# A change to a kernel

A Trainium2 kernel in Tile for eight cores. Each change is traced through the code before it is run; then its result is given, and at the end why.

## The inputs

From the reference program:

~~~python
kernel_name = 'mk_adj_preln_d4_adj_128_13c5c0'
~~~

The reference program's inputs, by name, type and shape, before any split over the cores:

~~~text
x: bfloat16 [32, 512, 128]
adj: bfloat16 [512, 512]
L0_gnn_others_weight: bfloat16 [128, 128]
L0_gnn_self_weight: bfloat16 [128, 128]
L0_gnn_att_weight: bfloat16 [256, 1]
L1_gnn_Wp: bfloat16 [128, 128]
L1_gnn_bp: bfloat16 [128]
L1_gnn_a_src: bfloat16 [128]
L1_gnn_a_dst: bfloat16 [128]
L1_gnn_gat_g: bfloat16 [128]
L1_gnn_gat_b: bfloat16 [128]
L1_gnn_eps: bfloat16 [1]
L1_gnn_W1: bfloat16 [128, 128]
L1_gnn_b1: bfloat16 [128]
L1_gnn_mlp_g: bfloat16 [128]
L1_gnn_mlp_b: bfloat16 [128]
L1_gnn_W2: bfloat16 [128, 128]
L1_gnn_b2: bfloat16 [128]
L2_gnn_W: bfloat16 [128, 128]
L2_gnn_a: bfloat16 [256, 1]
L2_gnn_bias: bfloat16 [128]
L3_gnn_W: bfloat16 [2, 128, 128]
L3_gnn_e: bfloat16 [1, 256]
L3_gnn_bias: bfloat16 [128]
~~~

## The kernel

This version passes the check below. Parts that the changes do not touch are left out, as marked.

~~~python
import concourse.bass as bass
from concourse import mybir
from concourse.libnrt import PhysicalAddress, get_dma_mask_from_physical, logical_to_physical_core_id
ACT = mybir.ActivationFunctionType
OP = mybir.AluOpType
BF = mybir.dt.bfloat16
F32 = mybir.dt.float32
NB = 4
CL = 28.0
WARM = 0
def input_shard_spec():
    return {"x": (("core_a", "core_b", "hbm"), None, None)}
def kernel(tc, ins, outs):
    nc = tc.nc
    V, S, G, PE, SP = nc.vector, nc.scalar, nc.gpsimd, nc.tensor, nc.sync
    ins = {k: v[tuple(slice(None) for _ in v.shape)] for k, v in ins.items()}
    out = outs[0][:, :, :]
    with (
        tc.sbuf_pool(name="cst", bufs=1) as cst,
        tc.sbuf_pool(name="big", bufs=1) as big,
        tc.sbuf_pool(name="wk", bufs=1) as wk,
        tc.psum_pool(name="pbg", bufs=2) as pbg,
    ):
        cur = [0]
        def ps(name):
            return pbg.tile([128, 4, 128], F32, name=name, tag=f"pb{cur[0]}")
        def pt(name):
            return pbg.tile([128, 4, 128], BF, name=name, tag=f"pb{cur[0]}")
        def sm(name):
            return pbg.tile([128, 128], F32, name=name, tag=f"pb{cur[0]}")
        def tmp(shape, dt, name, tag):
            return wk.tile(shape, dt, name=name, tag=tag[1:] if tag[0] == "@" else f"{tag}_{cur[0]}")
        S.preload_act_table_set("natural_log_exp_and_others")
        ones = cst.tile([128, 128], BF, name="ones")
        G.memset(ones[:], 1.0)
        idn = cst.tile([128, 128], BF, name="idn")
        G.affine_select(out=idn[:], in_=ones[:], pattern=[[-1, 128]], compare_op=OP.is_equal, fill=0.0, base=0, channel_multiplier=1)
        col = lambda n: ins[n].rearrange("(o u) -> o u", u=1)
        row = lambda n: ins[n].rearrange("(u f) -> u f", u=1)
        X = [big.tile([128, 4, 128], BF, name=f"x{b}") for b in range(NB)]
        def load_x(b):
            SP.dma_start(out=X[b][:].rearrange("p (a c) f -> p a (c f)", a=2),
                         in_=ins["x"][b].rearrange("(a p c) f -> p a (c f)", a=2, c=2))
        av = cst.tile([128, 6], BF, name="av")
        adj = big.tile([128, 4, 512], BF, name="adj")
        wo, wp, wg, w1, wsf, w2 = (cst.tile([128, 128], BF, name=n) for n in ("wo", "wp", "wg", "w1", "wsf", "w2"))
        w3 = cst.tile([128, 2, 128], BF, name="w3")
        cols = cst.tile([128, 7], BF, name="cols")
        rw1 = cst.tile([1, 128], BF, name="rw1")
        rw3 = cst.tile([2, 128], BF, name="rw3")
        ecol = cst.tile([128, 3], BF, name="ecol")
        load_x(0)
        S.dma_start(out=wo[:], in_=ins["L0_gnn_others_weight"])
        S.dma_start(out=av[:, 0:2], in_=ins["L0_gnn_att_weight"].rearrange("(h o) u -> o (h u)", h=2))
        SP.dma_start(out=adj[:].rearrange("p (a c) j -> p a (c j)", a=2),
                     in_=ins["adj"].rearrange("(a p c) j -> p a (c j)", a=2, c=2))
        load_x(1)
        S.dma_start(out=wp[:], in_=ins["L1_gnn_Wp"])
        S.dma_start(out=wg[:], in_=ins["L2_gnn_W"])
        G.dma_start(out=av[:, 2:3], in_=col("L1_gnn_a_src"))
        G.dma_start(out=av[:, 3:4], in_=col("L1_gnn_a_dst"))
        G.dma_start(out=cols[:, 0:1], in_=col("L1_gnn_bp"))
        G.dma_start(out=av[:, 4:6], in_=ins["L2_gnn_a"].rearrange("(h o) u -> o (h u)", h=2))
        load_x(2)
        SP.dma_start(out=wsf[:], in_=ins["L0_gnn_self_weight"])
        load_x(3)
        SP.dma_start(out=w1[:], in_=ins["L1_gnn_W1"])
        for i, n in ((4, "L1_gnn_gat_g"), (5, "L1_gnn_gat_b"), (6, "L1_gnn_b1")):
            G.dma_start(out=cols[:, i:i + 1], in_=col(n))
        for i, n in ((1, "L1_gnn_mlp_g"), (2, "L1_gnn_mlp_b")):
            SP.dma_start(out=cols[:, i:i + 1], in_=col(n))
        SP.dma_start(out=cols[:, 3:4], in_=col("L1_gnn_eps").to_broadcast([128, 1]))
        bcol = cst.tile([128, 1], BF, name="bcol")
        SP.dma_start(out=bcol[:], in_=col("L2_gnn_bias"))
        SP.dma_start(out=w2[:], in_=ins["L1_gnn_W2"])
        SP.dma_start(out=rw1[:], in_=row("L1_gnn_b2"))
        SP.dma_start(out=ecol[:, 0:2], in_=ins["L3_gnn_e"].rearrange("u (h t) -> t (u h)", h=2))
        SP.dma_start(out=ecol[:, 2:3], in_=ins["L3_gnn_e"][0:1, 255:256].to_broadcast([128, 1]))
        SP.dma_start(out=w3[:], in_=ins["L3_gnn_W"].rearrange("k f g -> f k g"))
        V.memset(rw3[:], -1.0)
        SP.dma_start(out=rw3[0:1, :], in_=row("L3_gnn_bias"))
        epst = cst.tile([128, 1], F32, name="epst")
        V.memset(epst[:], 1e-5)
        tiny = cst.tile([128, 1], F32, name="tiny")
        V.memset(tiny[:], 1e-36)
        neg1 = cst.tile([128, 1], F32, name="neg1")
        V.memset(neg1[:], -1.0)
        ones5 = cst.tile([128, 512], BF, name="ones5")
        V.memset(ones5[:], 1.0)
        sel = cst.tile([128, 16], BF, name="sel")
        V.memset(sel[:], 0.0)
        cen = cst.tile([128, 128], BF, name="cen")
        V.tensor_scalar(cen[:], idn[:], -1.0 / 128, None, OP.add)
        def nat(tile3, t):
            a, c = t // 2, t % 2
            return tile3[:, 256 * a:256 * a + 256].rearrange("p (q c) -> p q c", c=2)[:, :, c]
        def ts(t):
            return slice(t * 128, t * 128 + 128)
        def flat(t):
            return t[:].rearrange("p a b -> p (a b)")
        MN = big.tile([128, 4, 512], BF, name="MN")
        MT = big.tile([128, 4, 512], BF, name="MT")
        A2 = big.tile([128, 4, 512], BF, name="A2")
        deg2 = cst.tile([128, 4], F32, name="deg2")
        we = cst.tile([128, 2, 4], BF, name="we")
        wpc = cst.tile([128, 128], BF, name="wpc")
        w1c = cst.tile([128, 128], BF, name="w1c")
        bd4 = cst.tile([4, 4, 128], BF, name="bd4")
        cf = cst.tile([128, 9], F32, name="cf")
        whi = cst.tile([128, 2, 3], BF, name="whi")
        wlo = cst.tile([128, 2, 3], BF, name="wlo")
        cadd = cst.tile([128, 3, 4], F32, name="cadd")
        def setup_scores0():
            pw = pt("pw0")
            PE.transpose(pw[:, 0, :], wo[:], idn[:])
            woT = cst.tile([128, 128], BF, name="woT")
# ... lines 117 to 119 left out
            wv = cst.tile([128, 3], F32, name="wv0")
            V.tensor_copy(out=wv[:, 1:3], in_=psw[:, 0:2])
            V.tensor_tensor(out=wv[:, 0:1], in0=wv[:, 1:2], in1=wv[:, 2:3], op=OP.add)
            h0 = cst.tile([128, 3], BF, name="h0")
            V.tensor_copy(out=h0[:], in_=wv[:])
            l0 = cst.tile([128, 3], BF, name="l0")
            V.tensor_tensor(out=l0[:], in0=wv[:], in1=h0[:], op=OP.subtract)
            for k, src in ((0, h0), (1, l0)):
                V.tensor_copy(out=we[:, :, k:k + 1], in_=src[:, 0:1].unsqueeze(1).to_broadcast([128, 2, 1]))
                V.tensor_copy(out=we[:, :, 2 + k], in_=src[:, 1:3])
        def setup_masks():
            V.tensor_scalar(MN[:], adj[:], 0.0, None, OP.is_gt)
            yield
            for kt in range(4):
                if kt:
                    yield
                pm = pt("pm")
                for it in range(4):
                    PE.transpose(pm[:, it, :], nat(MN[:, it, :], kt), idn[:])
                S.copy(out=MT[:, kt, :], in_=flat(pm))
            yield
            pd2 = sm("pd2")
            for kt in range(4):
                for it in (2, 3):
                    PE.matmul(pd2[:, kt:kt + 1], nat(MN[:, it, :], kt), ones[:, 0:1], start=(it == 2), stop=(it == 3))
            V.tensor_scalar(deg2[:], pd2[:, 0:4], 1e-5, None, OP.max)
        def setup_rest():
            wT = cst.tile([128, 3, 128], BF, name="wT")
            pw = pt("pw")
            for i, w in enumerate((wp, wg, w1)):
                PE.transpose(pw[:, i, :], w[:], idn[:])
            V.tensor_copy(out=wT[:], in_=pw[:, 0:3, :])
            bpb = cst.tile([128, 128], BF, name="bpb")
# ... lines 153 to 160 left out
            ws = cst.tile([128, 3, 3], F32, name="ws")
            pv3 = psw[:, 0:6].rearrange("p (g k) -> p g k", k=2)
            for k, (src, f) in enumerate(((0, -0.8), (1, 0.2), (1, 0.8))):
                V.tensor_scalar(ws[:, :, k], pv3[:, :, src], f, None, OP.mult)
            V.tensor_copy(out=whi[:], in_=ws[:, 0:2, :])
            V.tensor_tensor(out=wlo[:], in0=ws[:, 0:2, :], in1=whi[:], op=OP.subtract)
            V.tensor_copy(out=cadd[:], in_=ws[:, 2, :].unsqueeze(2).to_broadcast([128, 3, 4]))
            pc = ps("pcw")
            PE.matmul(pc[:, 0, :], wT[:, 0, :], cen[:], start=True, stop=True)
# ... lines 170 to 183 left out
        ef = cst.tile([128, 2], F32, name="ef")
        de = cst.tile([128, 2], F32, name="de")
        ecol32 = cst.tile([128, 1], F32, name="ecol32")
        chk = cst.tile([128, 8], F32, name="chk")
        def setup_ef():
            V.tensor_copy(out=ecol32[:], in_=ecol[:, 2:3])
            V.tensor_scalar(de[:], ecol[:, 0:2], ecol[:, 2:3], None, OP.subtract)
            V.tensor_scalar(ef[:], de[:], 40.0, -40.0, OP.min, OP.max)
            S.activation(ef[:], ef[:], ACT.Exp)
        dev = big.tile([128, 4, 512], BF, name="dev")
        def setup_checks():
            pd = sm("pdall")
            for g, f in enumerate((lambda k, t: MT[:, k, ts(t)], lambda k, t: nat(MN[:, k, :], t), lambda k, t: dev[:, k, ts(t)])):
                for t in range(4):
                    for k in range(4):
                        PE.matmul(pd[:, 8 * g + t:8 * g + t + 1], f(k, t), ones[:, 0:1], start=(k == 0), stop=(k == 3))
            V.tensor_reduce(out=chk[:, 0:2], in_=pd[:, 0:16].rearrange("p (g t) -> p g t", g=2)[:, :, 0:4], op=OP.min, axis=AX)
            V.tensor_reduce(out=chk[:, 2:3], in_=pd[:, 16:20], op=OP.max, axis=AX)
            V.tensor_reduce(out=chk[:, 3:4], in_=de[:], op=OP.max, axis=AX, apply_absolute_value=True)
            V.tensor_scalar(chk[:, 0:2], chk[:, 0:2], 0.5, None, OP.is_lt)
            V.tensor_scalar(chk[:, 2:3], chk[:, 2:3], 1e-12, None, OP.is_gt)
            V.tensor_scalar(chk[:, 3:4], chk[:, 3:4], 40.0, None, OP.is_gt)
        def flag():
            V.tensor_reduce(out=chk[:, 4:5], in_=SC[:].rearrange("p b k -> p (b k)"), op=OP.max, axis=AX, apply_absolute_value=True)
            V.tensor_reduce(out=chk[:, 5:6], in_=UV[:].rearrange("p b l k -> p (b l k)"), op=OP.max, axis=AX, apply_absolute_value=True)
            V.tensor_scalar(chk[:, 4:5], chk[:, 4:5], 60.0, None, OP.is_gt)
            V.tensor_scalar(chk[:, 5:6], chk[:, 5:6], 24.0, None, OP.is_gt)
            c16 = cst.tile([128, 1], BF, name="c16")
            V.tensor_reduce(out=c16[:], in_=chk[:, 0:6], op=OP.max, axis=AX)
            pf = sm("pflag")
            PE.matmul(pf[0:1, 0:1], c16[:], ones[:, 0:1], start=True, stop=True)
            fl = cst.tile([1, 1], mybir.dt.int32, name="fl")
            V.tensor_scalar(fl[:], pf[0:1, 0:1], 1.0, None, OP.min)
            return fl
        def setup_a2():
            G.tensor_copy(out=A2[:], in_=MT[:])
            for t in range(4):
                V.scalar_tensor_tensor(A2[:, t, ts(t)], idn[:], cf[:, 2:3], MT[:, t, ts(t)], OP.mult, OP.add)
        SC = big.tile([128, NB, 6], F32, name="SC")
        UV = big.tile([128, NB, 2, 12], F32, name="UV")
        def keep_warm(tile, n=1):
            if slow_now[0]:
                return
            for _ in range(n):
                PE.matmul(flat(tile), idn[:], flat(MT)[:, 0:512], start=True, stop=True)
        slow_now = [False]
        def spread(col, name):
            rb = ps(name)
            for t in range(4):
                PE.matmul(rb[:, t, :], col[:, t:t + 1].to_broadcast([128, 128]), idn[:], start=True, stop=True)
            return rb
        def square_sums(sq):
            ss = sm("ss")
            for t in range(4):
                PE.matmul(ss[:, t:t + 1], sq[:, ts(t)], ones[:, 0:1], start=True, stop=True)
            return ss
# ... lines 240 to 253 left out
        def inv_std(ss, eps):
            rs = tmp([128, 4], F32, name="rs", tag="rs")
            S.activation(rs[:], ss[:, 0:4], ACT.Ln, scale=1.0 / 128, bias=eps[:])
            rs16 = tmp([128, 4], BF, name="rs16", tag="rs16")
            S.activation(rs16[:], rs[:], ACT.Exp, scale=-0.5)
            return rs16
        AX = mybir.AxisListType.X
        FILL = 9e15
        def softmax_rows(sc, mask, name):
            pen = tmp([128, 512], F32, name="pen", tag="pen")
            dims = dict(a=2, c=2) if len(mask.shape) == 4 else None
            view = (lambda t: t[:].rearrange("p (a c q) -> p a c q", **dims)) if dims else (lambda t: t[:])
            V.tensor_scalar(view(pen), mask, FILL, -FILL, OP.mult, OP.add)
            V.tensor_tensor(out=view(sc), in0=view(sc), in1=mask, op=OP.mult)
# ... lines 268 to 275 left out
        def spread2(col, n, name):
            hi = tmp([128, 4], BF, name="hi", tag="hi")
            lo = tmp([128, 4], BF, name="lo", tag="lo")
            V.tensor_copy(out=hi[:, 0:n], in_=col)
            V.tensor_tensor(out=lo[:, 0:n], in0=col, in1=hi[:, 0:n], op=OP.subtract)
            rb = ps(name)
            for t in range(n):
                PE.matmul(rb[:, t, :], hi[:, t:t + 1].to_broadcast([128, 128]), idn[:], start=True, stop=False)
                PE.matmul(rb[:, t, :], lo[:, t:t + 1].to_broadcast([128, 128]), idn[:], start=False, stop=True)
            out_ = tmp([128, 4, 128], F32, name="spr", tag="spr")
            V.tensor_copy(out=out_[:], in_=rb[:])
            return out_
        def slow_layer0(XT, hT, sc0):
# ... lines 289 to 296 left out
            E = tmp([128, 4, 512], BF, name="E", tag="E")
# ... lines 298 to 315 left out
        def slow_attention(ph, uvr, rs, weighted):
# ... lines 317 to 319 left out
            hp = tmp([128, 4, 128], BF, name="hp", tag="hp")
            V.tensor_tensor(out=hp[:], in0=ph[:], in1=rs[:].unsqueeze(2).to_broadcast([128, 4, 128]), op=OP.mult)
            vB = spread2(uv2[:, 1, :], 4, "vB")
            E = tmp([128, 4, 512], BF, name="E", tag="E")
            qv = lambda t, it: t[:, it, :].rearrange("p (a q c) -> p a c q", a=2, c=2)
            for it in range(4):
                sc = tmp([128, 512], F32, name="sc", tag="sc")
# ... lines 327 to 329 left out
                W = tmp([128, 512], BF, name="W", tag="W")
# ... lines 331 to 343 left out
        def layer0(b, slow=False):
# ... lines 345 to 348 left out
            XT = tmp([128, 512], BF, name="XT", tag="XT")
            S.copy(out=XT[:], in_=flat(pT))
            yield
            xr, lv = yield from fstats(XT)
# ... lines 353 to 357 left out
            hT = tmp([128, 512], BF, name="hT", tag="hT")
            r4 = lambda t: t[:].rearrange("f (a c) p -> f a c p", a=2)
            marks[b] = V.tensor_tensor(out=hT[:].rearrange("f (a p c) -> f a c p", a=2, c=2), in0=r4(rb), in1=r4(xr), op=OP.mult).ins
            yield
# ... lines 362 to 392 left out
            z = tmp([128, 2, 4], F32, name="z", tag="z")
            qb = p32[:, 4:6].unsqueeze(1).to_broadcast([128, 2, 2])
            V.tensor_tensor(out=z[:, 0, :].rearrange("p (a c) -> p a c", a=2), in0=deg2[:].rearrange("p (a c) -> p a c", a=2),
                            in1=qb, op=OP.mult)
# ... lines 397 to 402 left out
            g2 = tmp([128, 4, 128], BF, name="g2", tag="g2")
            V.tensor_tensor(out=g1[:], in0=pho[:], in1=z[:, 0, :].unsqueeze(2).to_broadcast([128, 4, 128]), op=OP.mult)
            for t in range(4):
                S.activation(g2[:, t, :], pho[:, t, :], ACT.Copy, scale=z[:, 1, t:t + 1])
            yield
            pa = ps("pa")
            for h in range(2):
                for it in range(2):
                    for k in range(2):
                        PE.matmul(pa[:, 2 * h + it, :], MT[:, 2 * h + k, ts(it)], g1[:, 2 * h + k, :], start=(k == 0), stop=(k == 1))
            yield
            y0 = tmp([128, 2, 128], BF, name="y0", tag="y0")
            for it in range(2):
                S.activation(y0[:, it, :], pa[:, it, :], ACT.Copy, scale=p32[:, 2 * it:2 * it + 1])
            for it in range(2):
                V.scalar_tensor_tensor(y0[:, it, :], pa[:, 2 + it, :], p32[:, 2 * it + 1:2 * it + 2], y0[:, it, :], OP.mult, OP.add)
            yield
            px = ps("px")
# ... lines 421 to 429 left out
            x1 = tmp([128, 512], BF, name="x1", tag="x1")
            S.copy(out=x1[:], in_=flat(px))
            yield
            return x1
        def attention(xT, w, biased, li, uv, slow=False, last=False):
# ... lines 435 to 450 left out
            V.tensor_tensor(out=uvr[:], in0=pv[:, 0:12].rearrange("p (k t) -> p k t", k=3),
                            in1=rs[:].unsqueeze(1).to_broadcast([128, 3, 4]), op=OP.mult)
            if biased:
                V.tensor_tensor(out=uvr[:], in0=uvr[:], in1=cadd[:], op=OP.add)
# ... lines 455 to 463 left out
            V.tensor_scalar(uv, flat(uvr), CL, -CL, OP.min, OP.max)
            if last:
                with tc.high_priority():
                    flags.append(flag())
            yield
            r16 = tmp([128, 4], BF, name="r16", tag="r16")
# ... lines 470 to 480 left out
            r = tmp([128, 512], BF, name="r", tag="r")
            S.copy(out=r[:], in_=flat(prb))
            rd = tmp([128, 4], F32, name="rd", tag="rd")
            V.tensor_tensor(out=rd[:], in0=rs[:], in1=dg[:, 0, :], op=OP.mult)
            d16 = tmp([128, 4], BF, name="d16", tag="d16")
            V.tensor_copy(out=d16[:], in_=dg[:, 0, :])
            hp = tmp([128, 4, 128], BF, name="hp", tag="hp")
            V.tensor_tensor(out=hp[:], in0=ph[:], in1=rd[:].unsqueeze(2).to_broadcast([128, 4, 128]), op=OP.mult)
            yield
            E = tmp([128, 4, 512], BF, name="E", tag="E")
            for t in (3, 0, 1, 2):
                V.tensor_scalar(E[:, t, :], r[:], dg[:, 1, t:t + 1], None, OP.max)
                eng = G if t == 3 else V
                eng.tensor_tensor(out=E[:, t, :], in0=E[:, t, :], in1=MT[:, t, :], op=OP.mult)
            yield
            po = ps("po")
            keep_warm(po, WARM)
            pz = sm("pzz")
            for n, jt in enumerate((0, 1, 3, 2)):
                for it in range(4):
                    PE.matmul(pz[:, it:it + 1], E[:, jt, ts(it)], d16[:, jt:jt + 1], start=(n == 0 and it == 0), stop=(n == 3), skip_group_check=True)
                PE.matmul(flat(po), hp[:, jt, :], E[:, jt, :], start=(n == 0), stop=(n == 3))
            yield
            return po, pz
        def layer1(b, x1, slow=False):
# ... lines 506 to 511 left out
            if slow:
                V.memset(z2[:], 1.28e-3)
            else:
                S.activation(z2[:], pz[:, 0:4], ACT.Square, scale=1.28e-3 ** 0.5)
            yield
# ... lines 517 to 534 left out
            gw = tmp([128, 4, 128], BF, name="gw", tag="gw")
            S.copy(out=gw[:], in_=pg[:])
            yield
            pzz = ps("pz1")
# ... lines 539 to 566 left out
        def layer2(b, x2, slow=False):
            po, pz = yield from attention(x2, wg, False, 1, UV[:, b, 1, :], slow, b == NB - 1 and not slow)
            oc = tmp([128, 512], BF, name="oc", tag="og")
            S.copy(out=oc[:], in_=flat(po))
            rz16 = tmp([128, 4], BF, name="rz16", tag="rz16")
            if slow:
                V.memset(rz16[:], 1.0)
            else:
                rz = tmp([128, 4], F32, name="rz", tag="rz")
                S.activation(rz[:], pz[:, 0:4], ACT.Ln, bias=tiny[:])
                S.activation(rz16[:], rz[:], ACT.Exp, scale=-1.0)
            yield
            rb = spread(rz16, "rb")
            yield
            y = tmp([128, 512], BF, name="y", tag="y")
            V.tensor_tensor(out=y[:], in0=flat(rb), in1=oc[:], op=OP.mult)
            m = tmp([128, 512], BF, name="m", tag="m")
            S.activation(m[:], y[:], ACT.Relu, scale=-1.0, bias=cf[:, 6:7])
            S.activation(m[:], m[:], ACT.Exp, scale=-1.0)
            V.tensor_scalar(y[:], y[:], cf[:, 7:8], 0.0, OP.add, OP.max)
            V.tensor_tensor(out=y[:], in0=y[:], in1=x2[:], op=OP.add)
            yield
            x3 = tmp([128, 512], BF, name="x3", tag="x3")
            V.tensor_tensor(out=x3[:], in0=y[:], in1=m[:], op=OP.add)
            yield
            return x3
        AT = big.tile([128, 4, 512], BF, name="AT")
        DB = big.tile([128, 4, 128], BF, name="DB")
        ec = {}
        def build_a3():
            sl = cst.tile([128, 2, 128], BF, name="sl")
            G.affine_select(out=sl[:, 0, :], in_=ones[:], pattern=[[1, 128]], compare_op=OP.is_gt, fill=0.0, base=0, channel_multiplier=-1)
            G.affine_select(out=sl[:, 1, :], in_=ones[:], pattern=[[1, 128]], compare_op=OP.is_ge, fill=0.0, base=0, channel_multiplier=-1)
            iot = cst.tile([128, 256], F32, name="iot")
            G.iota(iot[:], pattern=[[1, 256]], base=0, channel_multiplier=0, allow_small_or_imprecise_dtypes=True)
            tcol = cst.tile([128, 2], F32, name="tcol")
            G.iota(tcol[:], pattern=[[128, 2]], base=1, channel_multiplier=1, allow_small_or_imprecise_dtypes=True)
            upc = big.tile([128, 4, 512], BF, name="upc")
            for t in range(4):
                G.affine_select(out=upc[:, t, :], in_=ones5[:], pattern=[[1, 512]], compare_op=OP.is_ge, fill=0.0,
                                base=-(256 * (t // 2) + t % 2), channel_multiplier=-2)
            ec.update(sl=sl, iot=iot, tcol=tcol, upc=upc)
            yield
            Lm = big.tile([128, 2, 512], BF, name="Lm")
            degc = cst.tile([128, 2], F32, name="degc")
            for it in range(2):
                pc = ps("pc")
                for kt in range(4):
                    PE.matmul(flat(pc), MT[:, kt, ts(it)], upc[:, kt, :], start=(kt == 0), stop=(kt == 3))
                V.scalar_tensor_tensor(Lm[:, it, :], flat(pc), 256.0, MN[:, it, :], OP.min, OP.mult)
                V.tensor_scalar(degc[:, it:it + 1], pc[:, 3, 127:128], 256.0, None, OP.min)
                yield
            deg16 = cst.tile([128, 2], BF, name="deg16")
            V.tensor_copy(out=deg16[:], in_=degc[:])
            yield
            po = sm("poff")
            for t in range(2):
                for t2 in range(2):
                    PE.matmul(po[:, t:t + 1], sl[:, 1 if t2 < t else 0, :], deg16[:, t2:t2 + 1], start=(t2 == 0), stop=(t2 == 1))
            yield
            off = cst.tile([128, 2], F32, name="off")
            inc = cst.tile([128, 2], F32, name="inc")
            off16 = cst.tile([128, 2], BF, name="off16")
            V.tensor_scalar(off[:], po[:, 0:2], 256.0, None, OP.min)
            V.tensor_tensor(out=inc[:], in0=off[:], in1=degc[:], op=OP.add)
            V.tensor_copy(out=off16[:], in_=off[:])
            RT = big.tile([128, 2, 256], BF, name="RT")
            for it in range(2):
                V.tensor_scalar(RT[:, it, :], iot[:], off[:, it:it + 1], None, OP.is_ge)
                V.scalar_tensor_tensor(RT[:, it, :], iot[:], inc[:, it:it + 1], RT[:, it, :], OP.is_lt, OP.mult)
            yield
            pof = sm("pof")
            for h in range(2):
                for it in range(2):
                    PE.matmul(pof[:, h:h + 1], RT[:, it, ts(h)], off16[:, it:it + 1], start=(it == 0), stop=(it == 1))
            yield
            tgt = cst.tile([128, 2], F32, name="tgt")
            V.tensor_tensor(out=tgt[:], in0=tcol[:], in1=pof[:, 0:2], op=OP.subtract)
            CC = big.tile([128, 2, 512], BF, name="CC")
            R1 = big.tile([128, 2, 2, 256], BF, name="R1")
            pr = pt("pr")
            for h in range(2):
                for it in range(2):
                    PE.transpose(pr[:, 2 * h + it, :], RT[:, it, ts(h)], idn[:])
            for h in range(2):
                yield
                pgm = ps("pgm")
                for it in range(2):
                    PE.matmul(flat(pgm), RT[:, it, ts(h)], Lm[:, it, :], start=(it == 0), stop=(it == 1))
                V.tensor_scalar(CC[:, h, :], flat(pgm), tgt[:, h:h + 1], None, OP.is_equal)
                prf = pr[:, 2 * h:2 * h + 2, :].rearrange("p a b -> p (a b)")
                V.tensor_scalar(R1[:, h, 0, :], prf, ef[:, h:h + 1], None, OP.mult)
                S.activation(R1[:, h, 1, :], prf, ACT.Copy, scale=-1.0)
            ATr = big.tile([128, 4, 256], BF, name="ATr")
            for j2 in range(2):
                yield
                pe = ps("pe")
                for j in range(2):
                    for h in range(2):
                        for k in range(2):
                            PE.matmul(pe[:, 2 * j:2 * j + 2, :].rearrange("p a b -> p (a b)"), nat(CC[:, h, :], 2 * j2 + j), R1[:, h, k, :],
                                      start=(h == 0 and k == 0), stop=(h == 1 and k == 1))
                V.tensor_tensor(out=ATr[:, 2 * j2:2 * j2 + 2, :], in0=pe[:].rearrange("p (j a) b -> p j (a b)", j=2),
                                in1=MT[:, 2 * j2:2 * j2 + 2, 0:256], op=OP.add)
            yield
            pzb = sm("pzb")
            for it in range(4):
                for jt in range(4):
                    lhs = ATr[:, jt, ts(it)] if it < 2 else MT[:, jt, ts(it)]
                    PE.matmul(pzb[:, it:it + 1], lhs, ones[:, 0:1], start=(jt == 0), stop=(jt == 3))
            rz = cst.tile([128, 4], F32, name="rz3")
            V.tensor_scalar(rz[:], pzb[:, 0:4], 1e-30, None, OP.max)
            V.reciprocal(out=rz[:], in_=rz[:])
            rz16 = cst.tile([128, 4], BF, name="rz163")
            V.tensor_copy(out=rz16[:], in_=rz[:])
            yield
            prz = spread(rz16, "prz")
            rzb = big.tile([128, 512], BF, name="rzb")
            S.copy(out=rzb[:], in_=flat(prz))
            yield
            for h, src in ((0, ATr[:]), (1, MT[:, :, 256:512])):
                V.tensor_tensor(out=AT[:, :, 256 * h:256 * h + 256], in0=src,
                                in1=rzb[:, 256 * h:256 * h + 256].unsqueeze(1).to_broadcast([128, 4, 256]), op=OP.mult)
            for t in range(4):
                G.tensor_tensor(out=DB[:, t, :], in0=AT[:, t, ts(t)], in1=idn[:], op=OP.mult)
            for t in range(4):
                G.tensor_tensor(out=AT[:, t, ts(t)], in0=AT[:, t, ts(t)], in1=DB[:, t, :], op=OP.subtract)
        def slow_a3():
            for kt in range(4):
                pm = pt("pms")
                for it in range(4):
                    PE.transpose(pm[:, it, :], nat(adj[:, it, :], kt), idn[:])
                V.tensor_copy(out=A2[:, kt, :], in_=flat(pm))
                V.scalar_tensor_tensor(A2[:, kt, ts(kt)], idn[:], cf[:, 2:3], A2[:, kt, ts(kt)], OP.mult, OP.add)
                yield
            Lm = tmp([128, 4, 512], BF, name="Lms", tag="@E_1")
            dg = tmp([128, 4, 4], F32, name="dgs", tag="dgs")
            d16 = tmp([128, 2, 4], BF, name="d16s", tag="d16s")
            for it in range(4):
                pc = ps("pcs")
                for kt in range(4):
                    PE.matmul(flat(pc), MT[:, kt, ts(it)], ec["upc"][:, kt, :], start=(kt == 0), stop=(kt == 3))
                V.scalar_tensor_tensor(Lm[:, it, :], flat(pc), 256.0, MN[:, it, :], OP.min, OP.mult)
                V.tensor_scalar(dg[:, 0, it:it + 1], pc[:, 3, 127:128], 256.0, None, OP.min)
                yield
            V.tensor_copy(out=d16[:, 0, :], in_=dg[:, 0, :])
            po = sm("poffs")
            for t in range(4):
                a, c = t // 2, t % 2
                src = [(ones[:], t2) for t2 in range(4) if t2 // 2 < a]
                src += [(ec["sl"][:, 1 if t2 % 2 < c else 0, :], t2) for t2 in range(4) if t2 // 2 == a]
                for n, (m, t2) in enumerate(src):
                    PE.matmul(po[:, t:t + 1], m, d16[:, 0, t2:t2 + 1], start=(n == 0), stop=(n == len(src) - 1))
            V.tensor_scalar(dg[:, 1, :], po[:, 0:4], 256.0, None, OP.min)
            V.tensor_tensor(out=dg[:, 2, :], in0=dg[:, 1, :], in1=dg[:, 0, :], op=OP.add)
            V.tensor_copy(out=d16[:, 1, :], in_=dg[:, 1, :])
            yield
            RT = tmp([128, 4, 256], BF, name="RTs", tag="@E_2")
            for it in range(4):
                V.tensor_scalar(RT[:, it, :], ec["iot"][:], dg[:, 1, it:it + 1], None, OP.is_ge)
                V.scalar_tensor_tensor(RT[:, it, :], ec["iot"][:], dg[:, 2, it:it + 1], RT[:, it, :], OP.is_lt, OP.mult)
            pof = sm("pofs")
            for h in range(2):
                for it in range(4):
                    PE.matmul(pof[:, h:h + 1], RT[:, it, ts(h)], d16[:, 1, it:it + 1], start=(it == 0), stop=(it == 3))
            V.tensor_tensor(out=dg[:, 3, 0:2], in0=ec["tcol"][:], in1=pof[:, 0:2], op=OP.subtract)
            yield
            CC = tmp([128, 2, 512], BF, name="CCs", tag="@E_3")
            RS = tmp([128, 2, 2, 512], BF, name="RSs", tag="E")
            de = tmp([128, 4], F32, name="des", tag="mx")
            dh = tmp([128, 4], BF, name="dhs", tag="hi")
            V.tensor_scalar(de[:, 0:2], ecol[:, 0:2], ecol[:, 2:3], None, OP.subtract)
            V.tensor_copy(out=dh[:, 0:2], in_=de[:, 0:2])
            V.tensor_tensor(out=de[:, 2:4], in0=de[:, 0:2], in1=dh[:, 0:2], op=OP.subtract)
            for h in range(2):
                pg = ps("pgms")
                for it in range(4):
                    PE.matmul(flat(pg), RT[:, it, ts(h)], Lm[:, it, :], start=(it == 0), stop=(it == 3))
                V.tensor_scalar(CC[:, h, :], flat(pg), dg[:, 3, h:h + 1], None, OP.is_equal)
                pr = pt("prs")
                for it in range(4):
                    PE.transpose(pr[:, it, :], RT[:, it, ts(h)], idn[:])
                V.tensor_scalar(RS[:, h, 0, :], flat(pr), de[:, h:h + 1], None, OP.mult)
                V.tensor_scalar(RS[:, h, 1, :], flat(pr), de[:, 2 + h:3 + h], None, OP.mult)
                yield
            for it in range(4):
                pe = ps("pes")
                for n in range(4):
                    PE.matmul(flat(pe), RS[:, n // 2, n % 2, ts(it)], CC[:, n // 2, :], start=(n == 0), stop=(n == 3))
                sc = tmp([128, 512], F32, name="sc", tag="sc")
                V.tensor_scalar(sc[:], flat(pe), ecol32[:, 0:1], None, OP.add)
                rz = softmax_rows(sc, MN[:, it, :], "a3")
                W = tmp([128, 512], BF, name="W", tag="W")
                V.tensor_scalar(W[:], sc[:], rz, None, OP.mult)
                pw = pt("pws")
                for jt in range(4):
                    PE.transpose(pw[:, jt, :], nat(W, jt), idn[:])
                V.tensor_copy(out=AT[:, :, ts(it)], in_=pw[:])
                V.tensor_tensor(out=DB[:, it, :], in0=AT[:, it, ts(it)], in1=idn[:], op=OP.mult)
                V.tensor_tensor(out=AT[:, it, ts(it)], in0=AT[:, it, ts(it)], in1=DB[:, it, :], op=OP.subtract)
                yield
        def layer3(x3, y):
            xr, lv = yield from fstats(x3)
            rs = tmp([128, 4], F32, name="rs", tag="rs")
            S.activation(rs[:], lv[:], ACT.Exp, scale=-0.5)
            gs = []
            for k in range(2):
                pgk = ps("pg3")
                for t in range(4):
                    PE.matmul(pgk[:, t, :], xr[:, t, :], w3[:, k, :], start=True, stop=True)
                gk = tmp([128, 4, 128], BF, name=f"gk{k}", tag=f"gk{k}")
                V.tensor_tensor(out=gk[:], in0=pgk[:], in1=rs[:].unsqueeze(2).to_broadcast([128, 4, 128]), op=OP.mult)
                gs.append(gk)
                yield
            py = ps("py")
            PE.matmul(py[:], ones[0:2, :], rw3[:].unsqueeze(1).to_broadcast([2, 4, 128]), start=True, stop=False, skip_group_check=True)
            for it in range(4):
                PE.matmul(py[:, it, :], x3[:, ts(it)], idn[:], start=False, stop=False, skip_group_check=True)
                PE.matmul(py[:, it, :], DB[:, it, :], gs[0][:, it, :], start=False, stop=False, skip_group_check=True)
                for jt in range(4):
                    PE.matmul(py[:, it, :], AT[:, jt, ts(it)], gs[1][:, jt, :], start=False, stop=(jt == 3), skip_group_check=True)
            yield
            S.copy(out=y[:], in_=py[:])
        ov = out.rearrange("(r b) (a p c) f -> b a p r (c f)", b=NB, a=2, c=2)
        def run(b, slow=False):
            x1 = yield from layer0(b, slow)
            x2 = yield from layer1(b, x1, slow)
            x3 = yield from layer2(b, x2, slow)
            yield from layer3(x3, YS[b] if slow else Y[b])
        def send(b, y):
            every = EV[b]
            mine = y[:].rearrange("p a b -> p (a b)")
            for arm in tc.SwitchCoreId([mybir.EngineType.Pool]):
                first = arm.logical - arm.logical % 8
                phys = [logical_to_physical_core_id(first + r, arm.node_id_4, trn_type="TRN2") for r in range(8)]
                r = arm.logical % 8
                if r == 0:
                    total = sum(bin(get_dma_mask_from_physical(p, phys[0])).count("1") for p in phys[1:])
                    cc.wait_entry_barrier(synchronizes=[every[:]])
                    cc.wait_inc(cc.sems[b], total, acquire=[every[:]])
                else:
                    pa = PhysicalAddress.from_phys(phys[0], node_id=arm.node_id_4)
                    cc.remote_dma(every[:, r - 1, :], mine, remote_sem=cc.sems[b], pid=pa.pnc, routing_id=pa.rid,
                                  dma_engine_mask=get_dma_mask_from_physical(phys[r], phys[0]))
            for a in range(2):
                SP.dma_start(out=ov[b, a][:, 0:1], in_=y[:, 2 * a:2 * a + 2, :].rearrange("p a b -> p (a b)").unsqueeze(1))
                SP.dma_start(out=ov[b, a][:, 1:8], in_=every[:, :, 256 * a:256 * a + 256])
        SKEW = 4
        EV = []
        flags = []
        YS = [big.tile([128, 4, 128], BF, name=f"ys{b}") for b in range(NB)]
        marks = {}
        Y = [big.tile([128, 4, 128], BF, name=f"y{b}") for b in range(NB)]
        for b in range(NB):
            EV.append(big.tile([128, 7, 512], BF, name=f"every{b}"))
        def prep():
            yield from setup_masks()
            yield
            setup_scores0()
            while 0 not in marks:
                yield
            with tc.issue_after(marks[0]):
                setup_rest()
                setup_ef()
            yield
            setup_a2()
            yield
            for k in range(4):
                G.tensor_tensor(out=dev[:, k, :], in0=adj[:, k, :], in1=MN[:, k, :], op=OP.subtract)
                G.tensor_tensor(out=dev[:, k, :], in0=dev[:, k, :], in1=dev[:, k, :], op=OP.mult)
            for _ in range(10):
                yield
            yield from build_a3()
            setup_checks()
        gens = [(SKEW * b, run(b), b) for b in range(NB)] + [(0, prep(), 3)]
        a4 = ins["adj"].rearrange("(p c) j -> p c j", c=4)
        for b in range(NB):
            SP.dma_start(out=EV[b][:, 0:4, :], in_=a4)
            SP.dma_start(out=EV[b][:, 4:7, :], in_=a4[:, 0:3, :])
        with tc.collective(replica_groups=[list(range(8))], shared_outs=[e[:] for e in EV], sems=NB) as cc:
            step = 0
            while gens:
                for item in list(gens):
                    if step >= item[0]:
                        cur[0] = item[2]
                        try:
                            next(item[1])
                        except StopIteration:
                            gens.remove(item)
                step += 1
            (fl,) = flags
            ET = mybir.EngineType
            bad = nc.values_load(fl[0:1, 0:1], engines=[ET.PE, ET.Activation, ET.DVE], min_val=0, max_val=1)
            cur[0] = 0
            slow_now[0] = True
            with tc.If(bad > 0):
                for g in [slow_a3()] + [run(b, True) for b in range(NB)]:
                    for _ in g:
                        pass
            bad_p = nc.values_load(fl[0:1, 0:1], engines=[ET.Pool], min_val=0, max_val=1)
            with tc.If(bad_p > 0):
                for b in range(NB):
                    G.tensor_copy(out=Y[b][:], in_=YS[b][:])
            for b in range(NB):
                send(b, Y[b])
~~~

## The check

Each version is built for the chip and then run in the instruction-level simulator with its race detector on. The run must end, and the outputs must be finite and agree with the reference within bounds. A version can fail by a data race, a semaphore race, a deadlock, NaN or inf, wrong values, a read of memory that it has not written, or a refusal by the build. The simulator fills memory that was never written with NaN and refuses most reads of bytes that still belong to an earlier tile. Tile gives a tile its slot at its first write; tiles of one tag take their slots in the order in which the code first writes them, while other ready work may be reordered; a deadlock over slots is found when the kernel is built.

## Change 1, to the kernel above

~~~diff
--- before.py
+++ after.py
@@ -785,17 +785,21 @@
                 PE.matmul(py[:, it, :], DB[:, it, :], gs[0][:, it, :], start=False, stop=False, skip_group_check=True)
                 for jt in range(4):
                     PE.matmul(py[:, it, :], AT[:, jt, ts(it)], gs[1][:, jt, :], start=False, stop=(jt == 3), skip_group_check=True)
-            yield
-            S.copy(out=y[:], in_=py[:])
+                if len(y) == 2 and it == 1:
+                    S.copy(out=y[0][:], in_=py[:, 0:2, :])
+            yield
+            if len(y) == 2:
+                S.copy(out=y[1][:], in_=py[:, 2:4, :])
+            else:
+                S.copy(out=y[0][:], in_=py[:])
         ov = out.rearrange("(r b) (a p c) f -> b a p r (c f)", b=NB, a=2, c=2)
         def run(b, slow=False):
             x1 = yield from layer0(b, slow)
             x2 = yield from layer1(b, x1, slow)
             x3 = yield from layer2(b, x2, slow)
             yield from layer3(x3, YS[b] if slow else Y[b])
-        def send(b, y):
-            every = EV[b]
-            mine = y[:].rearrange("p a b -> p (a b)")
+        def send(b, lo, y, every, sem, last):
+            n = y.shape[1]
             for arm in tc.SwitchCoreId([mybir.EngineType.Pool]):
                 first = arm.logical - arm.logical % 8
                 phys = [logical_to_physical_core_id(first + r, arm.node_id_4, trn_type="TRN2") for r in range(8)]
@@ -803,22 +807,23 @@
                 if r == 0:
                     total = sum(bin(get_dma_mask_from_physical(p, phys[0])).count("1") for p in phys[1:])
                     cc.wait_entry_barrier(synchronizes=[every[:]])
-                    cc.wait_inc(cc.sems[b], total, acquire=[every[:]])
+                    cc.wait_inc(sem, total, acquire=[every[:]])
                 else:
                     pa = PhysicalAddress.from_phys(phys[0], node_id=arm.node_id_4)
-                    cc.remote_dma(every[:, r - 1, :], mine, remote_sem=cc.sems[b], pid=pa.pnc, routing_id=pa.rid,
+                    cc.remote_dma(every[:, r - 1, :], flat(y), remote_sem=sem, pid=pa.pnc, routing_id=pa.rid,
                                   dma_engine_mask=get_dma_mask_from_physical(phys[r], phys[0]))
-            for a in range(2):
-                SP.dma_start(out=ov[b, a][:, 0:1], in_=y[:, 2 * a:2 * a + 2, :].rearrange("p a b -> p (a b)").unsqueeze(1))
-                SP.dma_start(out=ov[b, a][:, 1:8], in_=every[:, :, 256 * a:256 * a + 256])
+            for a in range(n // 2):
+                (S if last else SP).dma_start(out=ov[b, lo // 2 + a][:, 0:1],
+                                              in_=y[:, 2 * a:2 * a + 2, :].rearrange("p a b -> p (a b)").unsqueeze(1))
+            for a in range(n // 2):
+                SP.dma_start(out=ov[b, lo // 2 + a][:, 1:8], in_=every[:, :, 256 * a:256 * a + 256])
         SKEW = 4
-        EV = []
+        parts = lambda b: ((0, 2), (2, 2)) if b == NB - 1 else ((0, 4),)
         flags = []
-        YS = [big.tile([128, 4, 128], BF, name=f"ys{b}") for b in range(NB)]
+        YS = [[big.tile([128, n, 128], BF, name=f"ys{b}_{lo}") for lo, n in parts(b)] for b in range(NB)]
         marks = {}
-        Y = [big.tile([128, 4, 128], BF, name=f"y{b}") for b in range(NB)]
-        for b in range(NB):
-            EV.append(big.tile([128, 7, 512], BF, name=f"every{b}"))
+        Y = [[big.tile([128, n, 128], BF, name=f"y{b}_{lo}") for lo, n in parts(b)] for b in range(NB)]
+        EV = [[big.tile([128, 7, 128 * n], BF, name=f"every{b}_{lo}") for lo, n in parts(b)] for b in range(NB)]
         def prep():
             yield from setup_masks()
             yield
@@ -841,9 +846,11 @@
         gens = [(SKEW * b, run(b), b) for b in range(NB)] + [(0, prep(), 3)]
         a4 = ins["adj"].rearrange("(p c) j -> p c j", c=4)
         for b in range(NB):
-            SP.dma_start(out=EV[b][:, 0:4, :], in_=a4)
-            SP.dma_start(out=EV[b][:, 4:7, :], in_=a4[:, 0:3, :])
-        with tc.collective(replica_groups=[list(range(8))], shared_outs=[e[:] for e in EV], sems=NB) as cc:
+            for e in EV[b]:
+                w = e.shape[2]
+                SP.dma_start(out=e[:, 0:4, :], in_=a4[:, :, 0:w])
+                SP.dma_start(out=e[:, 4:7, :], in_=a4[:, 0:3, 0:w])
+        with tc.collective(replica_groups=[list(range(8))], shared_outs=[e[:] for ev in EV for e in ev], sems=NB + 1) as cc:
             step = 0
             while gens:
                 for item in list(gens):
@@ -866,6 +873,9 @@
             bad_p = nc.values_load(fl[0:1, 0:1], engines=[ET.Pool], min_val=0, max_val=1)
             with tc.If(bad_p > 0):
                 for b in range(NB):
-                    G.tensor_copy(out=Y[b][:], in_=YS[b][:])
+                    for y, ys in zip(Y[b], YS[b]):
+                        G.tensor_copy(out=y[:], in_=ys[:])
+            sems = list(cc.sems)
             for b in range(NB):
-                send(b, Y[b])
+                for i, (lo, _) in enumerate(parts(b)):
+                    send(b, lo, Y[b][i], EV[b][i], sems.pop(0), b == NB - 1)
~~~

### Trace

1. Hunks in order.
   - `layer3`: `y` becomes a list. With two parts, `y[0]` is copied from `py[:, 0:2, :]` after trip it=1, and `y[1]` from `py[:, 2:4, :]` after the yield. It touches one PSUM bank, tag `pb3`, or `pb0` in the slow pass.
   - `send`: takes `lo, y, every, sem, last`. It touches the remote DMA's source and destination, the semaphore, and the output DMAs on S or SP.
   - `parts`, `YS`, `Y`, `EV`: batch 3 is split into two tiles of n=2.
   - Fill DMAs: width `w` is taken from `e.shape[2]`. `shared_outs` has five entries and `sems=NB + 1`.
   - Tail: the Pool copy goes over pairs, and `sems.pop(0)` is used per part.

2. PSUM bits in `layer3`, b=3. `py` is 4*128*4 = 2048 bytes, one whole bank. The first matmul, `PE.matmul(py[:], ones[0:2, :], ..., start=True, stop=False, ...)`, writes all 512 columns, so every column's bit is set. Trip it=0 adds x3, DB*gs0 and four AT*gs1 products into columns 0..127, with `stop=True` at jt=3. Trip it=1 does the same for 128..255. The new ACT read comes then.
   - Does reading in the middle of the bank disturb the bits that it=2 and it=3 need? The Trainium skill's PSUM page says that only TensorE instructions change them and that a synchronised read of a partial sum mid-group is allowed. Columns 256..511 still accumulate onto the bias.
   - Is the value of columns 0..255 final at that read? No later matmul names `py[:, 0, :]` or `py[:, 1, :]`, and the last matmul before the read carries `stop=True`. The values are final.

3. Bank conflict. ACT reads columns 0..255 while PE goes on to `py[:, 2, :]` in the same bank and all four quadrants. That is the collision pair which the PSUM page warns of, even at disjoint columns.
   - Does anything order the two? `py` is one tile, and Tile's bank tracker serializes same-bank accesses by two engines within a tensor. The it=2 x3 matmul therefore waits for the ACT copy, and the copy waits for the it=1 jt=3 matmul.
   - The second copy of `py[:, 2:4, :]` waits for it=3. The cost is a PE pause, not a conflict.
   - Could that wait close a cycle? The copy needs only earlier PE work and a first write of `y[0]`, a `big` tile with its own name and no earlier user. No slot is needed from anything later.

4. The other branch. For b=0..2 `len(y) == 1`, so the mid-loop `if` is false and `S.copy(out=y[0][:], in_=py[:])` copies [128,4,128] as before. In the slow pass `YS[b] if slow else Y[b]` is a list as well, with the same split. Both destinations get [128,2,128] from [128,2,128]. An fp32 PSUM source into a BF SBUF tile on ScalarE is legal.

5. Tiles and names. `parts(3)` gives (0,2),(2,2); otherwise (0,4). Names are y0_0, y1_0, y2_0, y3_0, y3_2, and likewise for `ys` and `every`. All are distinct, so with `bufs=1` no two share a slot.
   - Bytes per partition: a Y row of 1024 becomes 512+512, and an EV row of 7168 becomes 3584+3584. There is no growth.
   - `YS`, `Y`, `EV` are built before the generators run. `parts` is defined above its first use.

6. Fills. For w=512, `e[:, 0:4, :]` is [128,4,512] from `a4[:, :, 0:512]`. For w=256, it is [128,4,256] from `a4[:, :, 0:256]`, and 4:7 takes three rows. All 7*w elements of each `every` are written before the collective opens, so the cores that receive nothing still read written bytes in `ov[b, ...][:, 1:8]`. Each of the five tiles is listed by `for ev in EV for e in ev`, so each has its place in `shared_outs`.

7. Semaphores. Sends in order: b=0,1,2 take sems 0,1,2; b=3 i=0 takes sem 3; b=3 i=1 takes sem 4. That is five pops from five.
   - Could the two halves of batch 3 fill each other's count? Each remote DMA names its own `sem`, and core 0 waits for `cc.wait_inc(sem, total, ...)`, where `total` sums the mask bits of seven senders, one send each per part. No count is shared.
   - Every core runs the same program, so the i-th pop on a sender matches the i-th on core 0.
   - Does core 0's Pool order stall? It waits on sem 0..4 in sequence. Senders send in the same sequence without needing anything from those waits beyond the entry barrier. No cycle forms.

8. Remote DMA shapes. `every[:, r - 1, :]` is [128,256] for r=1..7, indices 0..6 of 7. `flat(y)` on n=2 is [128,256]. For n=4 both are [128,512]. `flat` applies `t[:].rearrange`, so it takes the tile. The source `y` is written by ACT, possibly rewritten by the Pool copy in the If, and the tracked dependency covers both.

9. Output DMAs. For b=3, lo=0: a=0, `ov[3, 0]`, with y columns 0:2 flattened to [128,1,256]. For lo=2: `ov[3, 1]`. For n=4: a=0,1 with `every[:, :, 0:256]` and 256:512. Column t=2a+c of `y` matches the (a, c) layout, so tile part 1 is a=1. Rows 0:1 and 1:8 are disjoint, so ACT's DMAs and SP's DMAs never name the same DRAM bytes.
   - ACT as issuer: plain same-dtype copies are what SP and ACT may issue, by the skill's DMA page. Those DMAs wait for the Pool If, which reads `fl` and `YS` only; Pool does not wait for them before copying, so ACT in-order issue creates no loop. They come after all of ACT's compute in the code.
   - SP's read of `every` follows core 0's `acquire=[every[:]]` for that same part's tile. On the other cores the fill is the writer.

10. Pool copy. `zip(Y[b], YS[b])` pairs equal shapes: [128,4,128], or twice [128,2,128]. SBUF to SBUF is legal on GpSimd. The loop's `y` is not read elsewhere in that scope. `layer3` and `send` have their own parameter.

11. Left-out lines: parts of `fstats`, `layer0`, `layer1` and `attention` are unseen, but the diff changes no name that they are shown to use.

12. Weighing. No fault was met. The riskiest new access is ScalarE's read of `py[:, 0:2, :]` while its bank is still being accumulated into. It is closed by the whole-bank `start=True` bias matmul, by the `jt == 3` matmuls of it=0 and it=1 being the last into columns 0..255, and by Tile's ordering of same-bank accesses. The five semaphores match the five parts. What remains is builder behaviour over five shared outputs. The forecast is a pass.

Verdict before the run: it passes the check (chance of passing: 87 in 100).

### Result

The version passed the check.

## Why change 1 passed

A near version deadlocked:

~~~text
concourse.bass_interp.DeadlockException: Deadlock detected!
Tile ys3_195 (needed by I-4628, InstTensorCopy from kernel.py::792) is waiting for a slot of tag 'ys3' (without tag= or offset=, a tile's tag is its name) of pool 'big' (bufs=1); all of that tag's slots are held by ys3_194.
If the tiles on a line above must be live at the same time, raise bufs= for their tag or give some of them another tag.
Core 0, ins I-8724, BassTileRelease from test.py::544 deadlocked waiting for instruction I-4628, InstTensorCopy from kernel.py::792 to complete in instruction I-8724
Core 0 deadlocked waiting for tile slot ys3_195 (space=SB, bytes=65536, tag=Some("ys3_big_98")) in instruction I-4628
~~~

From that version to this one:

~~~diff
--- before.py
+++ after.py
@@ -821,8 +821,8 @@
         parts = lambda b: ((0, 2), (2, 2)) if b == NB - 1 else ((0, 4),)
         flags = []
-        YS = [[big.tile([128, n, 128], BF, name=f"ys{b}") for _, n in parts(b)] for b in range(NB)]
+        YS = [[big.tile([128, n, 128], BF, name=f"ys{b}_{lo}") for lo, n in parts(b)] for b in range(NB)]
         marks = {}
-        Y = [[big.tile([128, n, 128], BF, name=f"y{b}") for _, n in parts(b)] for b in range(NB)]
-        EV = [[big.tile([128, 7, 128 * n], BF, name=f"every{b}") for _, n in parts(b)] for b in range(NB)]
+        Y = [[big.tile([128, n, 128], BF, name=f"y{b}_{lo}") for lo, n in parts(b)] for b in range(NB)]
+        EV = [[big.tile([128, 7, 128 * n], BF, name=f"every{b}_{lo}") for lo, n in parts(b)] for b in range(NB)]
         def prep():
             yield from setup_masks()
~~~

The place most likely to break was slot allocation for batch 3's split buffers. `parts` gives batch 3 two tiles per list, all from `big` with `bufs=1`, and a tile without `tag=` takes its name as its tag.

The passing version names them `name=f"ys{b}_{lo}"`, likewise `y` and `every`, so `ys3_0` and `ys3_2` each own a slot. Both halves must be live together: `layer3` writes `y[0]` and `y[1]`, and the tail's `G.tensor_copy(out=y[:], in_=ys[:])` reads both only after both were written.

The near version used `name=f"ys{b}"` for both halves. Its message says `ys3_195`, needed by I-4628, waits for a slot of tag `ys3` held by `ys3_194`. A release, I-8724, whose tile the message does not name, waits for I-4628. The holder is read after the second tile's first write, so the slot can never free. The rule (name as tag, one slot) comes from the message. The message shows only `ys3`; the near version shared the names `y3` and `every3` in the same way, and that these would stick too is inferred from the rule.

The other risk, ScalarE reading `py[:, 0:2, :]` while PE continues in that bank, is kept safe by Tile's same-bank ordering within a tensor, and by the `stop=(jt == 3)` product being the last into those columns.

On a chip. No chip run of this version is shown, and a pass in the simulator leaves that open.

The trace in hindsight. Step 5 decided it: distinct names, so no shared slot under `bufs=1`; step 12 ranked the PSUM read higher.

Step 7 is false in "Does core 0's Pool order stall? It waits on sem 0..4 in sequence": `cc.wait_inc` without blocking executes nothing and holds no engine. Core 0's later accesses to that part's `every` tile wait for the count. Five pops for five sems is right.

Step 9 is right that the Pool If reads only `fl` and `YS`, but it leaves out that the copies also write `Y`, which is why the DMAs wait.

The pass settles, for the simulator, the doubt over five shared outputs. Step 11 guessed nothing about left-out lines.

To carry over. When one named tile is split into several made in a loop or comprehension in a `bufs=1` pool, check that each tile live at the same time gets its own name or tag, or that `bufs=` is raised for their tag.
